# A change to a kernel

A Trainium2 kernel in raw Bass. Each change is traced through the code before it is run; then its result is given, and at the end why.

## The inputs

From the reference program:

~~~python
kernel_name = 'mk_conv_preact_d4_conv_nchw8_r4_8d78a8'
~~~

The reference program's inputs, by name, type and shape:

~~~text
x: float32 [4, 8, 256, 256]
L0_conv_weight: float32 [8, 8, 3, 3]
L0_conv_bias: float32 [8]
L1_conv_weight: float32 [8, 8, 3, 3]
L1_conv_bias: float32 [8]
L2_conv_w1: float32 [8, 256, 1024]
L2_conv_b1: float32 [8, 1024]
L2_conv_w2: float32 [8, 1024, 256]
L2_conv_b2: float32 [8, 256]
L3_conv_weight: float32 [8, 8, 3, 3]
L3_conv_bias: float32 [8]
~~~

## The kernel

This version passes the check below. Parts that the changes do not touch are left out, as marked.

~~~python
from contextlib import ExitStack
import concourse.bass as bass
from concourse import mybir
ALU = mybir.AluOpType
ACT = mybir.ActivationFunctionType
F32 = mybir.dt.float32
F16 = mybir.dt.float16
U32 = mybir.dt.uint32
ds = bass.ds
P = 128
NB, NC, NH, NW = 4, 8, 256, 256
R = 8
W2 = 2
HALF_P = NC * R
NT = NH // R
NJ = NW // W2
IMG = NT * NJ
CH = 512
NCH = IMG // CH
TC = CH // NJ
NPR = NCH // 2
QUAD = 4
NQ = NCH // QUAD
PITCH = NJ + 2
GROUP = 2 * R * W2
EPS = 1e-5
NE, NF = 8, 1024
LAST = NE - 2
ENDING = ((LAST, 0, LAST), (LAST + 1, 0, LAST + 1), (LAST, 1, LAST + 2), (LAST + 1, 1, LAST + 3))
FT = NF // P
DH = W2
NPAIR = NB // 2
NBLK = 2
TOK = NBLK * P
BLOCKS = 2 * NBLK
XS, WS, HS = 64.0, 256.0, 16.0
HK = 48
KH = HK + 1
ABOVE, BELOW, THIRD, DEAL = 0, 1, 2, 3
SIDE, EDGE, CWN = P, P + HALF_P, P + 2 * HALF_P
RING = 5
G_RING = 4
G2_BANK, TR_BANK, STAT_BANK, LAST_STAT_BANK = 4, 6, 5, 6
L3_BANKS = (1, 2, 3, 0, 7, 4, 5)
WARM_UP = 8
WARM_TILES = 14
THIRDS_BY_ACT = ((0, 0), (8, 0), (9, 0), (10, 0), (11, 0))
RSTD_STEPS = 3
HALO_HALF = 128
X0_CUTS = (0, 3, 5, 7, 8)
PRODUCTS = ((0, 0), (1, 0), (0, 1))
def pieces(g):
    if g == 0:
        return [(0, 1), (1, 1), (2, 2), (4, 1), (5, 1), (6, 2)]
    return [(0, 2), (2, 2), (4, 1), (5, 1), (6, 2)]
PIECES = [(g, i, n) for g in range(12) for i, n in pieces(g)]
PIECE_OF = {(g, i + k): m for m, (g, i, n) in enumerate(PIECES) for k in range(n)}
FIRST_PIECE = {g: PIECE_OF[g, 0] for g in range(12)}
ORDER = [("c", g, i) for g in range(8) for i in range(NCH)]
ORDER += [("y", b, i) for b in range(3) for i in range(NCH)]
ORDER += [("c", 8, i) for i in range(QUAD)] + [("y", 3, i) for i in range(QUAD)]
ORDER += [("c", 8, i) for i in range(QUAD, NCH)] + [("y", 3, i) for i in range(QUAD, NCH)]
ORDER += [("c", 9, i) for i in range(NCH)]
ORDER += [("c", g, i) for g in range(10, 12) for i in range(NCH)]
X_NEW_AT = {k: n + 1 for n, k in enumerate(ORDER)}
PREPARED = {(6, 0, 1): (0, 1), (6, QUAD, 0): (2, 3), (6, QUAD, 1): (4, 5),
            (7, 0, 0): (6, 7), (7, 0, 1): (8, 9), (7, QUAD, 0): (10, 11),
            (7, QUAD, 1): (12, 13, 14, 15)}
def stat_of_step(g):
    return g if g < 8 else g + 4
def image_of_step(g):
    return g % 4
SLOTS = 3
SLOT = [g % SLOTS for g in range(8)] + [g % SLOTS for g in range(4)]
HAD = [max((f for f in range(g) if SLOT[f] == SLOT[g]), default=None) for g in range(12)]
USES = [SLOT[:g].count(SLOT[g]) for g in range(12)]
def bass_program(nc, x, consts, ones, cw, w1, w2, yd, out):
    ctx = ExitStack()
    def at(name, offset, shape, dt):
        return nc.alloc_sbuf_tensor_at(name, shape, dt, offset=offset)
    def sem(name):
        return nc.alloc_semaphore(name)
    base = (nc.sbuf_base + 31) // 32 * 32
    X_OFF = base
    XY_OFF = X_OFF + NB * IMG * 4
    XN_OFF = XY_OFF + NB * IMG * 4
    XN_SLOT = 2 * NT * PITCH * 2
    HALO_OFF = XN_OFF + 2 * XN_SLOT
    CW_OFF = HALO_OFF + 2 * XN_SLOT
    SCR_OFF = CW_OFF + 3 * 2 * CWN * 2
    C_OFF = SCR_OFF + 2 * 2 * CH * 4
    X = at("X", X_OFF, [P, NB * IMG], F32)
    XT = at("XT", XY_OFF, [P, NB, DH, NE, 2, TOK], F16)
    YT = at("YT", XY_OFF, [P, NB, NBLK, NE, NW], F32)
    YX = at("YX", XY_OFF, [P, NB * IMG], F32)
    XN = [at(f"XN{s}", XN_OFF + s * XN_SLOT, [P, 2, NT, PITCH], F16) for s in range(2)]
    HALO = [at(f"HALO{s}", HALO_OFF + s * XN_SLOT, [P, 2, NT, PITCH], F16) for s in range(2)]
    THIRD_OFF = XY_OFF + 3 * IMG * 4 - 2 * XN_SLOT
    XN.append(at("XN2", THIRD_OFF, [P, 2, NT, PITCH], F16))
    HALO.append(at("HALO2", THIRD_OFF + XN_SLOT, [P, 2, NT, PITCH], F16))
    HID = [at(f"HID{p}", XN_OFF + p * XN_SLOT, [P, 2, FT, CH], F16) for p in range(NPAIR)]
    W1F = at("W1F", HALO_OFF, [P, DH * NF], F32)
    W1S = at("W1S", HALO_OFF + DH * NF * 4, [P, 2, DH * NF], F16)
    W2F = at("W2F", HALO_OFF + XN_SLOT, [P, FT * NW], F32)
    W2S = at("W2S", HALO_OFF + XN_SLOT + FT * NW * 4, [P, 2, FT * NW], F16)
    YL = at("YL", XY_OFF + 2 * IMG * 4, [P, BLOCKS, NW], F32)
    PRE = at("PRE", XY_OFF + 3 * IMG * 4, [P, NCH, CH], F32)
    PRE3 = at("PRE3", XN_OFF + XN_SLOT, [P, NCH, CH], F32)
    CWF = at("CWF", XY_OFF, [P, 3, CWN], F32)
    CWT = at("CWT", CW_OFF, [P, 2, 3, CWN], F16)
    SCR = at("SCR", SCR_OFF, [P, 2, 2 * CH], F32)
    o = C_OFF
    CONST = at("CONST", o, [P, 2 * P + FT * NE + NJ], F32); o += (2 * P + FT * NE + NJ) * 4
    ST = at("ST", o, [P, 4, NCH, 6], F32); o += 4 * NCH * 6 * 4
    MV = at("MV", o, [P, 16, 2], F32); o += 16 * 2 * 4
    SM = at("SM", o, [P, 16, 5], F32); o += 16 * 5 * 4
    SC = at("SC", o, [P, 16, 2], F32); o += 16 * 2 * 4
    RS = at("RS", o, [P, 8], F32); o += 32
    assert o <= nc.sbuf_usable_end, (o, nc.sbuf_usable_end)
    IDF, GRP, BT = CONST[:, 0:P], CONST[:, P:2 * P], CONST[:, 2 * P:2 * P + FT * NE]
    B2 = CONST[:, 2 * P + FT * NE:]
    HALF = RS[:, 2:3]
    PS = nc.alloc_psum_tensor("PS", [P, 8 * CH], F32)
    def bank(k, p0=0, p1=P):
        if isinstance(k, int):
            return PS[p0:p1, k * CH:(k + 1) * CH]
        return PS[p0:p1, ds(k * CH, CH)]
    def conv_bank(q):
        return q % RING if q < 8 * NCH else L3_BANKS[(q - 8 * NCH) % len(L3_BANKS)]
    def stat_psum(n, col):
        k = STAT_BANK if n < 12 else LAST_STAT_BANK
        return PS[:, k * CH + col:k * CH + col + 1]
    def pre(m):
        return PRE[:, m % NCH] if m < 3 * NCH else PRE3[:, m % NCH]
    def xt_part(m, part):
        b, t = m // NCH, m % NCH * TC
        return XT[:, b, :, :, part].rearrange("p w c (r t) -> p (w c) r t", r=R)[:, :, :, t:t + TC]
    def tr_bank(m):
        return bank(TR_BANK + m % 2).rearrange("p (t k r) -> p k r t", t=TC, r=R)
    def y_tokens(e, p, k):
        if isinstance(e, int):
            return YT[:, 2 * p + k // NBLK, k % NBLK, e]
        return YT[:, 2 * p + k // NBLK, k % NBLK, ds(e, 1)].rearrange("p e d -> p (e d)")
    def y_last(p, k):
        if p == 0:
            return SCR[:, k // 2, CH + k % 2 * NW:CH + (k % 2 + 1) * NW]
        return YL[:, k]
    def y_image(b):
        return YX[:, (0, 1, 0, 3)[b] * IMG:((0, 1, 0, 3)[b] + 1) * IMG]
    def y_chunk(b, i):
        return y_image(b)[:, i * CH:(i + 1) * CH]
    def load_outputs(queue, b, rows):
        queue.dma_start(y_image(b)[rows], yd[b][rows]).then_inc(y_in[b], 16)
    def load_first_experts(queue, b):
        for w in range(W2):
            load_outputs(queue, b, slice(w * HALF_P, (w + 1) * HALF_P - R))
    def load_last_expert(queue, b):
        for w in range(W2):
            load_outputs(queue, b, slice((w + 1) * HALF_P - R, (w + 1) * HALF_P))
    def x_chunk(b, i, n=1):
        return X[:, b * IMG + i * CH:b * IMG + (i + n) * CH]
    x0_in = [sem(f"x0_in{k}") for k in range(4)]
    x1_in = [sem(f"x1_in{k}") for k in range(2)]
# ... lines 164 to 195 left out
    g1_mm = sem("g1_mm")
    gelu_ok = sem("gelu_ok")
    hid_hi, hid_ok = sem("hid_hi"), sem("hid_ok")
    g2_mm = sem("g2_mm")
    yt_ok = sem("yt_ok")
# ... lines 201 to 204 left out
    def shifted_rows(queue, s, rows, src_rows, by, t0, nt, shift, signal):
        run = (nt - 1) * PITCH + NJ
        src = XN[s][src_rows].rearrange("p k t j -> p k (t j)")
        n = src.shape[0]
        dst = HALO[s][rows:rows + DEAL * (n - 1) + 1:DEAL].rearrange("p k t j -> p k (t j)")
        f = (t0 + by) * PITCH + 1 + shift
        queue.dma_start(dst[:, :, t0 * PITCH:t0 * PITCH + run], src[:, :, f:f + run]
                        ).then_inc(signal, 16)
    def neighbours(t0, t1):
        return ((0, R - 1, -1, max(t0, 1), t1), (1, 0, 1, t0, min(t1, NT - 1)))
    def halo_columns(queue, s, t0, t1, signal):
        for below, row, by, u0, u1 in neighbours(t0, t1):
            for half in range(2):
                shifted_rows(queue, s, half * HALF_P + (BELOW if below else ABOVE),
                             slice(row, P, R), by, u0, u1 - u0, 0, signal)
    def halo_thirds(queue, s, t0, t1, signal):
        for below, row, by, u0, u1 in neighbours(t0, t1):
            for half in range(2):
                w = 1 - half
                shifted_rows(queue, s, half * HALF_P + THIRD + DEAL * NC * below,
                             slice(w * HALF_P + row, (w + 1) * HALF_P, R),
                             by, u0, u1 - u0, -1 if w == 1 else 1, signal)
    block = ctx.enter_context(nc.Block())
    @block.sync
    def _(sp):
        def load_image(b, t0, t1, signal):
            sp.dma_start(X[:, b * IMG + t0 * NJ:b * IMG + t1 * NJ], x[b][:, t0 * NJ:t1 * NJ]
                         ).then_inc(signal, 16)
# ... lines 233 to 238 left out
        def halo_half(g, half):
# ... lines 240 to 242 left out
            if half == 0:
                if HAD[g] is not None:
                    sp.wait_ge(conv_mm, 2 * NCH * (HAD[g] + 1))
                sp.wait_ge(pads_ok[s], 1 if g < 8 else 2)
# ... lines 247 to 251 left out
        def halos(g):
            halo_half(g, 0)
            halo_half(g, 1)
        def store_tokens(src, b, k, e, signal):
            rows = yd[b].rearrange("(w c k r) (t j) -> c k (r t) w j", w=W2, c=NC, k=NBLK, j=NJ)
            dst = rows[e, k]
            sp.dma_start(dst, src.rearrange("p (w j) -> p w j", w=W2)).then_inc(signal, 16)
        def store_outputs(e, p, first):
            for k in range(BLOCKS):
                sp.wait_ge(yt_ok, first + k + 1)
                store_tokens(y_tokens(e, p, k), 2 * p + k // NBLK, k % NBLK, e, y_out[p])
        def store(b, first):
            for i in range(first, first + QUAD, 2):
                sp.wait_ge(x_new, X_NEW_AT["c", 8 + b, i + 1])
                sp.dma_start(out[b][:, i * CH:(i + 2) * CH], x_chunk(b, i, 2)
                             ).then_inc(out_done, 16)
        def store_last(n, k):
            p = ENDING[n][1]
            b = 2 * p + k // NBLK
            sp.wait_ge(yt_ok, BLOCKS * (NPAIR * LAST + n) + k + 1)
            store_tokens(y_last(p, k), b, k % NBLK, NE - 1, last_out[b])
        def load_ones(s):
            rows = HALO[s][HK:HK + HALF_P + 1:HALF_P, 0].rearrange("p t j -> p (t j)")
            sp.wait_ge(zero_ok[s], 4)
            sp.dma_start(rows, ones).then_inc(ones_in[s], 16)
        def load_w1(e):
            if e > 0:
                sp.wait_ge(w1_ok, e)
            sp.dma_start(W1F[:], w1[e if e < NE else e - 2]).then_inc(w1_in, 16)
        def load_w2(e):
            if e > 0:
                sp.wait_ge(w2_ok, e)
            sp.dma_start(W2F[:], w2[e if e < NE else e - 2]).then_inc(w2_in, 16)
# ... lines 285 to 330 left out
        for i in range(NCH):
            sp.wait_ge(x_new, X_NEW_AT["c", 11, i])
            sp.dma_start(out[NB - 1][:, i * CH:(i + 1) * CH], x_chunk(NB - 1, i)
                         ).then_inc(out_done, 16)
        sp.wait_ge(out_done, 16 * (NPR * (NB - 1) + NCH))
    @block.gpsimd
    def _(pool):
        def zero_halo(s, nth):
            for k, p0 in enumerate((0, HALF_P)):
                pool.memset(HALO[s][p0:p0 + HK, :, 0:NT:NT - 1], 0.0).then_inc(zero_ok[s], 1)
                pool.wait_ge(zero_ok[s], 2 * nth + k + 1)
        def zero_pads(s, nth):
            pool.memset(XN[s][:, :, :, 0:PITCH:PITCH - 1], 0.0).then_inc(pads_ok[s], 1)
            pool.wait_ge(pads_ok[s], nth + 1)
        def scale_and_bias(n):
            pool.wait_ge(var_ok, 2 * (n + 1))
            r0, t = RS[:, 0:1], RS[:, 1:2]
            pool.tensor_tensor(r0, SM[:, n, 2:3], HALF, ALU.pow).then_inc(rstd_ok, 1)
            pool.wait_ge(rstd_ok, RSTD_STEPS * n + 1)
            pool.tensor_scalar(t, r0, r0, SM[:, n, 4:5], ALU.mult, ALU.mult).then_inc(rstd_ok, 1)
            pool.wait_ge(rstd_ok, RSTD_STEPS * n + 2)
            pool.tensor_scalar(SC[:, n, 0:1], t, 1.5 * XS, r0, ALU.add, ALU.mult
                               ).then_inc(rstd_ok, 1)
            pool.wait_ge(rstd_ok, RSTD_STEPS * n + 3)
            pool.tensor_tensor(SC[:, n, 1:2], SM[:, n, 3:4], SC[:, n, 0:1], ALU.mult
                               ).then_inc(norm_ok, 1)
        def low_part(m):
            g, i, n = PIECES[m]
            s = SLOT[g]
            pool.wait_ge(xn_ok, m + 1)
            pool.wait_ge(hi_ok, m + 1)
            rows = slice(i * TC, (i + n) * TC)
            pool.tensor_tensor(XN[s][:, 1, rows, 1:NJ + 1],
                               SCR[:, m % 2, 0:n * CH].rearrange("p (t j) -> p t j", j=NJ),
                               XN[s][:, 0, rows, 1:NJ + 1], ALU.subtract).then_inc(lo_ok, 1)
        def low_parts(g, first=0, last=None):
            for k in range(len(pieces(g)))[first:last]:
                low_part(FIRST_PIECE[g] + k)
        def pre_chunk(m):
            b, j = m // NCH, m % NCH
            if NCH <= m < 3 * NCH:
                pool.wait_ge(pre_mm, m - NCH + 1)
            if m == 3 * NCH:
                pool.wait_ge(conv_mm, 2 * NCH * 8)
            pool.wait_ge(norm_ok, 8 + b + 1)
            pool.tensor_scalar(pre(m), x_chunk(b, j), SC[:, 8 + b, 0:1], SC[:, 8 + b, 1:2],
                               ALU.mult, ALU.add).then_inc(pre_ok, 1)
        pool.memset(HALF, -0.5).then_inc(half_ok, 1)
        pool.wait_ge(half_ok, 1)
# ... lines 380 to 383 left out
        pool.wait_ge(cw_whole, 1)
        pool.tensor_tensor(CWT[:, 1].rearrange("p l k -> p (l k)"), SCR[:, 0, 0:3 * CWN],
                           CWT[:, 0].rearrange("p l k -> p (l k)"), ALU.subtract
                           ).then_inc(cw_ok, 1)
# ... lines 388 to 406 left out
        pool.wait_ge(g1_mm, NE * NPAIR * FT)
        zero_halo(0, 1)
        scale_and_bias(12)
        low_parts(8)
        pool.wait_ge(g2_mm, BLOCKS * NPAIR * NE)
        zero_pads(1, 1)
        zero_halo(1, 1)
        scale_and_bias(13)
        low_parts(9)
        pool.wait_ge(x_new, X_NEW_AT["y", 2, NCH - 1])
        for b in range(2, NB):
            pool.wait_ge(last_out[b], 16 * NBLK)
        zero_halo(2, 1)
        zero_pads(2, 1)
        for g in range(10, 12):
            scale_and_bias(g + 4)
            low_parts(g)
    @block.scalar
    def _(act):
        act.dma_start(CONST[:], consts).then_inc(cst_in, 16)
        act.dma_start(CWF[:].rearrange("p l k -> p (l k)"), cw).then_inc(cw_in, 16)
        for s in range(SLOTS):
            rows = HALO[s][HK:HK + HALF_P + 1:HALF_P, 0].rearrange("p t j -> p (t j)")
            act.wait_ge(zero_ok[s], 2)
            act.dma_start(rows, ones).then_inc(ones_in[s], 16)
        act.wait_ge(half_ok, 1)
        act.activation(RS[:, 3:4], HALF, ACT.Gelu)
        def normalise_piece(m):
            g, i, n = PIECES[m]
            s, b, k = SLOT[g], image_of_step(g), stat_of_step(g)
            src = x_chunk(b, i, n)
            act.activation(XN[s][:, 0, i * TC:(i + n) * TC, 1:NJ + 1],
                           src.rearrange("p (t j) -> p t j", j=NJ), ACT.Identity,
                           bias=SC[:, k, 1:2], scale=SC[:, k, 0:1]).then_inc(hi_ok, 1)
            if m >= 2:
                act.wait_ge(lo_ok, m - 1)
            act.activation(SCR[:, m % 2, 0:n * CH], src, ACT.Identity,
                           bias=SC[:, k, 1:2], scale=SC[:, k, 0:1]).then_inc(xn_ok, 1)
        def slot_free(g):
            act.wait_ge(norm_ok, stat_of_step(g) + 1)
            if HAD[g] is not None:
                s, f = SLOT[g], HAD[g]
                act.wait_ge(conv_mm, 2 * NCH * (f + 1))
                act.wait_ge(halo_a[s], HALO_HALF * USES[g])
                act.wait_ge(halo_b[s], HALO_HALF * USES[g])
            if g == 8:
                act.wait_ge(hid_ok, NE * NPAIR * FT)
            if g in (8, 9):
                act.wait_ge(g2_mm, BLOCKS * (2 * LAST + g - 5))
            if g == 10:
                act.wait_ge(x_new, X_NEW_AT["y", 2, NCH - 1])
                for b in range(2, NB):
                    act.wait_ge(last_out[b], 16 * NBLK)
        def normalise(g):
            slot_free(g)
            for k in range(len(pieces(g))):
                normalise_piece(FIRST_PIECE[g] + k)
        def xt_high(m):
            act.wait_ge(pre_mm, m + 1)
            act.copy(xt_part(m, 0), tr_bank(m)).then_inc(xt_hi, 1)
        def split_high(src, dst, landed, made, e):
            act.wait_ge(landed, 16 * e + 16)
            act.activation(dst[:, 0], src[:], ACT.Copy, scale=WS).then_inc(made, 1)
        def gelu(e, ft, a):
            act.wait_ge(g1_mm, a + 1)
            act.activation(SCR[:, ft % 2, 0:CH], bank(ft % G_RING), ACT.Gelu,
                           bias=BT[:, ds(e * FT + ft, 1)], scale=1.0 / (XS * WS)
                           ).then_inc(gelu_ok, 1)
        def first_hidden():
            for ft in range(FT):
                if ft == 0:
                    act.wait_ge(lo_ok, FIRST_PIECE[8])
                elif ft >= 2:
                    act.wait_ge(hid_ok, ft - 1)
                gelu(0, ft, ft)
                xt_high(2 * NCH + ft)
                if ft == 3:
                    split_high(W2F, W2S, w2_in, w2_hi, 0)
        def hidden(e, p):
            for ft in range(FT):
                act.wait_ge(hid_ok, e * 16 + p * FT + (ft - 1))
                gelu(e, ft, e * 16 + p * FT + ft)
        def next_w1(e):
            act.wait_ge(g1_mm, e * 16)
            split_high(W1F, W1S, w1_in, w1_hi, e)
        def copy_out(to, k, done):
            act.wait_ge(g2_mm, done)
            act.activation(to, bank(G2_BANK + k % 2)[:, 0:NW], ACT.Copy,
                           scale=1.0 / (HS * WS)).then_inc(yt_ok, 1)
        def out_block(e, p, k):
            copy_out(y_tokens(e, p, k), k, e * (NPAIR * BLOCKS) + (p * BLOCKS + k + 1))
        def out_blocks(e):
            for p in range(NPAIR):
                for k in range(BLOCKS):
                    out_block(e, p, k)
        def ending_out(n, k):
            e, p, _ = ENDING[n]
            to = y_last(p, k) if e == NE - 1 else y_tokens(e, p, k)
            copy_out(to, k, BLOCKS * (2 * LAST + n) + k + 1)
        act.wait_ge(cw_in, 16)
        act.activation(CWT[:, 0], CWF[:], ACT.Copy, scale=WS).then_inc(cw_hi, 1)
        act.activation(SCR[:, 0, 0:3 * CWN], CWF[:].rearrange("p l k -> p (l k)"), ACT.Copy,
                       scale=WS).then_inc(cw_whole, 1)
        act.wait_ge(cst_in, 16)
        act.wait_ge(cw_ok, 1)
        slot_free(0)
        for k in range(5):
            normalise_piece(k)
        act.wait_ge(lo_ok, PIECE_OF[0, QUAD] + 1)
        halo_thirds(act, 0, 0, NT // 2, halo_a[0])
        normalise_piece(5)
        for g in range(1, 8):
            normalise(g)
        for m in range(2 * NCH):
            xt_high(m)
            if m == NCH + 1:
                split_high(W1F, W1S, w1_in, w1_hi, 0)
        first_hidden()
        for k, last in enumerate((1, 4, 6, NCH)):
            for j in range((0, 1, 4, 6)[k], last):
                xt_high(3 * NCH + j)
            out_block(0, 0, k)
        hidden(0, 1)
        next_w1(1)
        for k in range(BLOCKS):
            out_block(0, 1, k)
        def expert(e):
            act.wait_ge(g2_mm, e * (NPAIR * BLOCKS))
            split_high(W2F, W2S, w2_in, w2_hi, e)
            with act.Fori(0, NPAIR) as p:
                hidden(e, p)
        with act.Fori(1, LAST) as e:
            expert(e)
            next_w1(e + 1)
            out_blocks(e)
        def first_experts(b, p):
            if b != 2:
                act.wait_ge(g1_mm, 16 * LAST + FT * (2 * p + 2))
            act.wait_ge(y_out[p], 16 * BLOCKS * (NE - 1))
            load_first_experts(act, b)
        def ending_hidden(k):
            e, p, load = ENDING[k]
            act.wait_ge(g2_mm, BLOCKS * (2 * LAST + k))
            split_high(W2F, W2S, w2_in, w2_hi, load)
            for ft in range(FT):
                a = 16 * LAST + FT * k + ft
                act.wait_ge(hid_ok, a - 1)
                gelu(e, ft, a)
                if p == 1:
                    act.wait_ge(gelu_ok, a + 1)
                    act.activation(HID[k % 2][:, 0, ft], SCR[:, ft % 2, 0:CH], ACT.Copy, scale=HS
                                   ).then_inc(hid_hi, 1)
                if (k, ft) == (3, 3):
                    act.wait_ge(x_new, X_NEW_AT["y", 0, NCH - 1])
                    first_experts(2, 1)
            if k == 1:
                first_experts(0, 0)
                first_experts(1, 0)
            elif k == 3:
                first_experts(3, 1)
            if k + 1 < len(ENDING):
# ... lines 568 to 574 left out
        def thirds(g, half):
            s = SLOT[g]
            act.wait_ge(pads_ok[s], 2)
            act.wait_ge(zero_ok[s], 4)
            act.wait_ge(conv_mm, 2 * NCH * (HAD[g] + 1))
            act.wait_ge(lo_ok, PIECE_OF[g, NCH - 1 if half else QUAD] + 1)
            halo_thirds(act, s, half * NT // 2, (half + 1) * NT // 2, (halo_a, halo_b)[half][s])
# ... lines 582 to 599 left out
    def _(dve):
        bn_count = [0]
        def stats_chunk(n, src, slot):
            dve.bn_stats(ST[:, n % 4, slot], src).then_inc(bn_ok, 1)
            bn_count[0] += 1
        def aggregate(n):
            dve.wait_ge(bn_ok, bn_count[0])
            dve.bn_aggr(MV[:, n], ST[:, n % 4].rearrange("p c s -> p (c s)")
                        ).then_inc(mv_ok, 1)
        def deviation(n):
            dve.wait_ge(mean_mm, n + 1)
            mean = stat_psum(n, 0)
            dve.tensor_tensor(SM[:, n, 0:1], MV[:, n, 0:1], mean, ALU.subtract
                              ).then_inc(dev_ok, 1)
            dve.tensor_scalar(SM[:, n, 3:4], mean, -1.0, None, ALU.mult).then_inc(dev_ok, 1)
            dve.wait_ge(dev_ok, 2 * n + 2)
            dve.scalar_tensor_tensor(out=SM[:, n, 1:2], in0=SM[:, n, 0:1],
                                     scalar=SM[:, n, 0:1], in1=MV[:, n, 1:2],
                                     op0=ALU.mult, op1=ALU.add).then_inc(spread_ok, 1)
        def variance(n):
            dve.wait_ge(var_mm, n + 1)
            dve.tensor_scalar(SM[:, n, 2:3], stat_psum(n, 1), EPS, None, ALU.add
                              ).then_inc(var_ok, 1)
            dve.tensor_scalar(SM[:, n, 4:5], stat_psum(n, 1), EPS, -0.5 * XS, ALU.add, ALU.mult
                              ).then_inc(var_ok, 1)
        def input_stats(b, i):
            if b == 0:
                if i in X0_CUTS:
                    dve.wait_ge(x0_in[X0_CUTS.index(i)], 16)
            elif b == 1:
                dve.wait_ge(x1_in[i // 4], 16)
            else:
                dve.wait_ge(x2_in if b == 2 else x3_in, 16)
            stats_chunk(b, x_chunk(b, i), i)
        def conv_update(g, i):
            q, xc = NCH * g + i, x_chunk(image_of_step(g), i)
            dve.wait_ge(conv_mm, 4 * (q // 2 + 1))
            dve.scalar_tensor_tensor(out=xc, in0=bank(conv_bank(q)), scalar=1.0 / (XS * WS),
                                     in1=xc, op0=ALU.mult, op1=ALU.add).then_inc(x_new, 1)
        def conv_stats(g, i):
            dve.wait_ge(x_new, X_NEW_AT["c", g, i])
            stats_chunk(4 + g, x_chunk(image_of_step(g), i), i)
        def xt_low(m):
            dve.wait_ge(xt_hi, m + 1)
            dve.tensor_tensor(xt_part(m, 1), tr_bank(m), xt_part(m, 0), ALU.subtract
                              ).then_inc(xt_lo, 1)
        def add_outputs(b, i):
            if i == 0:
                dve.wait_ge(y_in[b], 16 * 2 * W2)
            xc = x_chunk(b, i)
            dve.tensor_tensor(xc, y_chunk(b, i), xc, ALU.add).then_inc(x_new, 1)
        def mlp_stats(b, i):
            dve.wait_ge(x_new, X_NEW_AT["y", b, i])
            stats_chunk(12 + b, x_chunk(b, i), i)
        def add_half(b, first):
            for i in range(first, first + QUAD):
                add_outputs(b, i)
            for i in range(first, first + QUAD):
                mlp_stats(b, i)
        def add_bias(e):
            for i in range(NCH):
                xc = X[:, ds(e * IMG - (IMG - i * CH), CH)].rearrange("p (t j) -> p t j", j=NJ)
                dve.tensor_tensor(xc, xc, B2.unsqueeze(1).broadcast_to([P, TC, NJ]), ALU.add
                                  ).then_inc(bias_ok, 1)
        def split_low(src, dst, landed, high, made, e):
            dve.wait_ge(landed, 16 * e + 16)
            dve.wait_ge(high, e + 1)
            dve.scalar_tensor_tensor(out=dst[:, 1], in0=src[:], scalar=WS, in1=dst[:, 0],
                                     op0=ALU.mult, op1=ALU.subtract).then_inc(made, 1)
        for i in range(NCH):
            input_stats(0, i)
        aggregate(0)
        deviation(0)
        variance(0)
        for i in range(NCH):
            input_stats(1, i)
        aggregate(1)
        for n in (1, 2):
            for i in range(NCH):
                input_stats(n + 1, i)
                if i == 0:
                    deviation(n)
                if i == 2:
                    variance(n)
            aggregate(n + 1)
        for g in range(8):
            for i in range(0, NCH, QUAD):
                for m in PREPARED.get((g, i, 0), ()):
                    xt_low(m)
                for k in range(QUAD):
                    conv_update(g, i + k)
                if i > 0:
                    variance(3 + g)
                for m in PREPARED.get((g, i, 1), ()):
                    xt_low(m)
                for k in range(QUAD):
                    conv_stats(g, i + k)
                if i == 0:
                    deviation(3 + g)
                if (g, i) == (7, 0):
                    split_low(W1F, W1S, w1_in, w1_hi, w1_ok, 0)
            aggregate(4 + g)
        def hidden(e, p, extra=None, first=False):
            if not first:
                dve.wait_ge(g2_mm, e * (NPAIR * BLOCKS) + (p * BLOCKS - BLOCKS))
            for ft in range(FT):
                a = e * 16 + (p * FT + ft)
                dve.wait_ge(gelu_ok, a + 1)
                dve.tensor_scalar(HID[p][:, 0, ft], SCR[:, ft % 2, 0:CH], HS, None, ALU.mult
                                  ).then_inc(hid_hi, 1)
                dve.wait_ge(hid_hi, a + 1)
                dve.scalar_tensor_tensor(out=HID[p][:, 1, ft], in0=SCR[:, ft % 2, 0:CH],
                                         scalar=HS, in1=HID[p][:, 0, ft], op0=ALU.mult,
                                         op1=ALU.subtract).then_inc(hid_ok, 1)
                if extra is not None:
                    extra(ft)
        def next_w1(e):
            split_low(W1F, W1S, w1_in, w1_hi, w1_ok, e)
        def w2_parts(e):
            split_low(W2F, W2S, w2_in, w2_hi, w2_ok, e)
        def in_first(ft):
            xt_low(2 * NCH + ft)
            if ft == 3:
                deviation(11)
            if ft == 5:
                variance(11)
                w2_parts(0)
        hidden(0, 0, in_first, first=True)
        for j in range(NCH):
            xt_low(3 * NCH + j)
        dve.wait_ge(pre_mm, NB * NCH)
        hidden(0, 1, first=True)
        next_w1(1)
        dve.wait_ge(pre_ok, NB * NCH)
        with dve.Fori(1, NB + 1) as e:
            w2_parts(e)
            for p in range(NPAIR):
                hidden(e, p)
            next_w1(e + 1)
            add_bias(e)
        w2_parts(NB + 1)
        for p in range(NPAIR):
            hidden(NB + 1, p)
        next_w1(NB + 2)
        def ending_hidden(k, extra=None):
            e, p, load = ENDING[k]
            dve.wait_ge(g2_mm, BLOCKS * (2 * LAST + k - 1))
            for ft in range(FT):
                a = 16 * LAST + FT * k + ft
                if p == 0:
                    dve.wait_ge(gelu_ok, a + 1)
                    dve.tensor_scalar(HID[k % 2][:, 0, ft], SCR[:, ft % 2, 0:CH], HS, None,
                                      ALU.mult).then_inc(hid_hi, 1)
                dve.wait_ge(hid_hi, a + 1)
                dve.scalar_tensor_tensor(out=HID[k % 2][:, 1, ft], in0=SCR[:, ft % 2, 0:CH],
                                         scalar=HS, in1=HID[k % 2][:, 0, ft], op0=ALU.mult,
                                         op1=ALU.subtract).then_inc(hid_ok, 1)
                if extra is not None:
                    extra(ft)
        def in_third(ft):
            if ft == 5:
                dve.wait_ge(bias_ok, NB * NCH)
            if ft >= 5:
                add_outputs(0, ft - 5)
        def in_fourth(ft):
            if ft == 0:
                deviation(12)
            if ft == 2:
                variance(12)
            if ft >= 2:
                add_outputs(1, ft - 2)
        for n in range(2):
            w2_parts(LAST + n)
            ending_hidden(n)
            next_w1(LAST + n + 1)
        w2_parts(LAST + 2)
        ending_hidden(2, in_third)
        next_w1(LAST + 3)
        for i in range(3, QUAD):
            add_outputs(0, i)
        for i in range(QUAD):
            mlp_stats(0, i)
        add_half(0, QUAD)
        aggregate(12)
        w2_parts(LAST + 3)
        ending_hidden(3, in_fourth)
        for i in range(6, NCH):
            add_outputs(1, i)
        for i in range(NCH):
            mlp_stats(1, i)
        aggregate(13)
        deviation(13)
        add_outputs(2, 0)
        add_outputs(2, 1)
        variance(13)
        add_outputs(2, 2)
        add_outputs(2, 3)
        for i in range(QUAD):
            mlp_stats(2, i)
        add_half(2, QUAD)
        aggregate(14)
        def last_updates(g, i, n):
            for k in range(QUAD):
                conv_update(g, i + k)
                if n is not None and k == 1:
                    deviation(n)
                if n is not None and k == 3:
                    variance(n)
        last_updates(8, 0, 14)
# ... lines 809 to 818 left out
    def _(pe):
        def group_mean(n):
            pe.wait_ge(mv_ok, n + 1)
            if n >= 1:
                pe.wait_ge(var_ok, 2 * n)
            pe.matmul(stat_psum(n, 0), GRP, MV[:, n, 0:1], start=True, stop=True
                      ).then_inc(mean_mm, 1)
        def group_variance(n):
            pe.wait_ge(spread_ok, n + 1)
            pe.matmul(stat_psum(n, 1), GRP, SM[:, n, 1:2], start=True, stop=True
                      ).then_inc(var_mm, 1)
        def centre(g, i):
            s, l, q = SLOT[g], g // 4, NCH * g + i
            tail = q - 8 * NCH
            if tail >= len(L3_BANKS):
                f = q - len(L3_BANKS)
                pe.wait_ge(x_new, X_NEW_AT["c", f // NCH, f % NCH])
            elif tail >= 0:
                pe.wait_ge(gelu_ok, NE * NPAIR * FT)
                if tail >= 5:
                    pe.wait_ge(yt_ok, NE * NPAIR * BLOCKS)
            elif q >= RING:
                pe.wait_ge(x_new, X_NEW_AT["c", (q - RING) // NCH, (q - RING) % NCH])
            to, rows = bank(conv_bank(q)), slice(i * TC, (i + 1) * TC)
            for n, (part, w) in enumerate(((0, 0), (0, 1), (1, 0))):
                if n == 0:
                    pe.wait_ge(hi_ok, PIECE_OF[g, i] + 1)
                if n == 2:
                    pe.wait_ge(lo_ok, PIECE_OF[g, i] + 1)
                pe.matmul(to, CWT[:, w, l, 0:P], XN[s][:, part, rows, 1:NJ + 1],
                          start=(n == 0), stop=False)
        def sides(g, i, part, w, signal=None):
            s, l, k = SLOT[g], g // 4, conv_bank(NCH * g + i)
            rows, last = slice(i * TC, (i + 1) * TC), signal is conv_mm
            odd = pe.matmul(bank(k, HALF_P, P), CWT[0:HALF_P, w, l, SIDE:EDGE],
                            XN[s][0:HALF_P, part, rows, 2:NJ + 2], start=False, stop=last)
            even = pe.matmul(bank(k, 0, HALF_P), CWT[HALF_P:P, w, l, SIDE:EDGE],
                             XN[s][HALF_P:P, part, rows, 0:NJ], start=False, stop=last)
            if signal is not None:
                even.then_inc(signal, 1)
                odd.then_inc(signal, 1)
        def halo(g, i, part, w, signal=None):
            s, l, k = SLOT[g], g // 4, conv_bank(NCH * g + i)
            rows, last = slice(i * TC, (i + 1) * TC), signal is conv_mm
            kh = KH if part == 0 else HK
            even = pe.matmul(bank(k, 0, HALF_P), CWT[0:kh, w, l, EDGE:CWN],
                             HALO[s][0:kh, part, rows, 0:NJ], start=False, stop=last)
            odd = pe.matmul(bank(k, HALF_P, P), CWT[HALF_P:HALF_P + kh, w, l, EDGE:CWN],
                            HALO[s][HALF_P:HALF_P + kh, part, rows, 0:NJ],
                            start=False, stop=last)
            if signal is not None:
                even.then_inc(signal, 1)
                odd.then_inc(signal, 1)
        def tiles(g, i0):
            arrived = halo_a if i0 == 0 else halo_b
            pe.wait_ge(arrived[SLOT[g]], HALO_HALF * (USES[g] + 1))
            crossed = 2 * (NCH * g + i0)
            for a, b, signal in ((0, 1, cross_mm), (2, 3, cross_mm),
                                 (1, 0, conv_mm), (3, 2, conv_mm)):
                if signal is conv_mm:
                    crossed += 4
                    pe.wait_ge(cross_mm, crossed)
                for n, (part, w) in enumerate(PRODUCTS):
                    sides(g, i0 + a, part, w, signal if n == 2 else None)
                    halo(g, i0 + b, part, w, signal if n == 2 else None)
        def before_step(g):
            if g == 0:
                pe.wait_ge(cw_ok, 1)
            pe.wait_ge(pads_ok[SLOT[g]], 1 if g < 8 else 2)
            pe.wait_ge(zero_ok[SLOT[g]], 2 if g < 8 else 4)
            pe.wait_ge(ones_in[SLOT[g]], 16 if g < 8 else 32)
        def pre_transposes(m):
            pe.wait_ge(pre_ok, m + 1)
            if m >= 2:
                pe.wait_ge(xt_lo, m - 1)
            to = bank(TR_BANK + m % 2)
            for t in range(TC):
                mm = pe.transpose(to[:, t * P:(t + 1) * P],
                                  pre(m)[:, t * NJ:(t + 1) * NJ], IDF)
            mm.then_inc(pre_mm, 1)
        def hidden(e, p, between=None, part_of_end=None):
            for ft in range(FT):
                if part_of_end is None:
                    a, load = e * 16 + (p * FT + ft), e
                else:
                    a, load = 16 * LAST + FT * part_of_end + ft, ENDING[part_of_end][2]
                if isinstance(e, int) and a < G_RING:
                    pe.wait_ge(x_new, X_NEW_AT["c", 7, NCH - G_RING + a])
                else:
                    pe.wait_ge(gelu_ok, a - (G_RING - 1))
                if ft == 0:
                    pe.wait_ge(w1_ok, load + 1)
                    if isinstance(e, int) and e == 0:
                        pe.wait_ge(xt_lo, 2 * NCH * (p + 1))
                n = 0
                for h in range(DH):
                    for part, w in ((0, 0), (1, 0), (0, 1)):
                        if isinstance(e, int):
                            rhs = XT[:, 2 * p:2 * p + 2, h, e, part]
                        else:
                            rhs = XT[:, 2 * p:2 * p + 2, h, ds(e, 1), part].rearrange(
                                "p b e k -> p b (e k)")
                        mm = pe.matmul(
                            bank(ft % G_RING),
                            W1S[:, w, h * NF + ft * P:h * NF + (ft + 1) * P],
                            rhs, start=(n == 0), stop=(n == 3 * DH - 1))
                        n += 1
                mm.then_inc(g1_mm, 1)
                if between is not None:
                    between(ft)
        def output(e, p, k, between=None, part_of_end=None):
            if part_of_end is None:
                done, ready = e * (NPAIR * BLOCKS) + (p * BLOCKS + k), e * 16 + p * FT
                load, slot = e, p
            else:
                done, ready = BLOCKS * (2 * LAST + part_of_end) + k, 16 * LAST + FT * part_of_end
                load, slot = ENDING[part_of_end][2], part_of_end % 2
            if isinstance(e, int) and BLOCKS * (NPAIR * e + p) + k < 2:
                pe.wait_ge(var_ok, 2 * 12)
            else:
                pe.wait_ge(yt_ok, done - 1)
            tokens = slice(k * P, (k + 1) * P)
            to = bank(G2_BANK + k % 2)
            for ft in range(FT):
                if k == 0:
                    pe.wait_ge(hid_ok, ready + (ft + 1))
                if ft == 0 and k == 0:
                    pe.wait_ge(w2_ok, load + 1)
                for part, w in PRODUCTS:
                    mm = pe.matmul(to[:, 0:NW], HID[slot][:, part, ft, tokens],
                                   W2S[:, w, ft * NW:(ft + 1) * NW],
                                   start=(ft == 0 and part == w),
                                   stop=(ft == FT - 1 and w == 1))
                if ft == FT - 1:
                    mm.then_inc(g2_mm, 1)
                if between is not None:
                    between(k * FT + ft)
        def expert(e):
            for p in range(NPAIR):
                hidden(e, p)
            for p in range(NPAIR):
                for k in range(BLOCKS):
                    output(e, p, k)
        pe.wait_ge(cst_in, 16)
        group_mean(0)
        group_variance(0)
        for _ in range(WARM_UP):
            pe.matmul(PS[:, 0:P], GRP, IDF, start=True, stop=True)
        for g in range(8):
            before_step(g)
            for i in range(0, NCH, QUAD):
                for k in range(QUAD):
                    centre(g, i + k)
                    if (g, i, k) in ((0, 0, 1), (0, 0, 3)):
                        group_mean((k + 1) // 2)
                        group_variance((k + 1) // 2)
                        for _ in range(WARM_TILES // 2):
                            pe.matmul(bank(TR_BANK), CWT[:, 0, 0, 0:P], XN[0][:, 0, 0:TC, 1:NJ + 1],
                                      start=True, stop=True)
                if i > 0:
                    group_mean(3 + g)
                for m in PREPARED.get((g, i, 0), ()):
                    pre_transposes(m)
                tiles(g, i)
                if i > 0:
                    group_variance(3 + g)
                for m in PREPARED.get((g, i, 1), ()):
                    pre_transposes(m)
        def in_first_hidden(ft):
            pre_transposes(2 * NCH + ft)
            if ft == 3:
                group_mean(11)
            if ft == 5:
                group_variance(11)
        def in_first_output(n):
            steps = [4, 8, 10, 14, 18, 20, 24, 26]
            if n in steps:
                pre_transposes(3 * NCH + steps.index(n))
        hidden(0, 0, in_first_hidden)
        for k in range(BLOCKS):
            output(0, 0, k, in_first_output)
        hidden(0, 1)
        for k in range(BLOCKS):
            output(0, 1, k)
        with pe.Fori(1, LAST) as e:
            expert(e)
        def in_fourth_hidden(ft):
            if ft == 1:
                group_mean(12)
            if ft == 3:
                group_variance(12)
        def in_fourth_output(n):
            if n == 3 * FT + 6:
                group_mean(13)
        for n, (e, p, _) in enumerate(ENDING):
            hidden(e, p, in_fourth_hidden if n == 3 else None, n)
            for k in range(BLOCKS):
                output(e, p, k, in_fourth_output if n == 3 else None, n)
        for g in range(8, 12):
            before_step(g)
            for i in range(0, NCH, QUAD):
                for k in range(QUAD):
                    if g < 10 and i + k == NCH - 1:
                        group_mean(g + 6)
                    centre(g, i + k)
                    if (g, i, k) == (8, 0, 0):
                        group_variance(13)
                if g < 10 and i > 0:
                    group_variance(g + 6)
                tiles(g, i)
    ctx.close()
CONVS = ("L0", "L1", "L3")
def conv_bands(np, weights, biases):
    bands = np.zeros((3, P, CWN), np.float32)
    for l in range(3):
        taps = weights[l].transpose(1, 2, 3, 0)
        centre = np.zeros((W2, NC, R, W2, NC, R), np.float32)
        side = np.zeros((W2, NC, R, NC, R), np.float32)
        for ro in range(R):
            for ri in range(max(0, ro - 1), min(R, ro + 2)):
                for wo in range(W2):
                    for wi in range(W2):
                        centre[wi, :, ri, wo, :, ro] = taps[:, ri - ro + 1, wi - wo + 1]
                side[0, :, ri, :, ro] = taps[:, ri - ro + 1, 2]
                side[1, :, ri, :, ro] = taps[:, ri - ro + 1, 0]
        edge = np.zeros((W2, HALF_P, NC, R), np.float32)
        for wo in range(W2):
            for below in range(2):
                ro, ky = (R - 1, 2) if below else (0, 0)
                for wi in range(W2):
                    r0 = (BELOW if below else ABOVE) + DEAL * NC * wi
                    edge[wo, r0:r0 + DEAL * NC:DEAL, :, ro] = taps[:, ky, wi - wo + 1]
                r0 = THIRD + DEAL * NC * below
                edge[wo, r0:r0 + DEAL * NC:DEAL, :, ro] = taps[:, ky, 2 * wo]
            edge[wo, HK] = biases[l][:, None]
        bands[l, :, 0:P] = centre.reshape(P, P)
        bands[l, :, SIDE:EDGE] = side.reshape(P, HALF_P)
        bands[l, :, EDGE:CWN] = edge.reshape(P, HALF_P)
    return bands.transpose(1, 0, 2).reshape(P, 3 * CWN)
def kernel(**inputs):
    import concourse.bacc as bacc
    import numpy as np
    from concourse.bass_utils import run_bass_kernel_spmd
    nc = bacc.Bacc("TRN2", target_bir_lowering=False, num_devices=1)
    given = {name: np.asarray(a) for name, a in inputs.items()}
    arrays = {}
    tiled = given["x"].reshape(NB, NC, NT, R, NJ, W2)
    arrays["x"] = tiled.transpose(0, 5, 1, 3, 2, 4).reshape(NB, P, IMG)
# ... lines 1067 to 1079 left out
    t = {name: nc.dram_tensor(name, a.shape, F16 if name == "ones" else F32,
                              kind="ExternalInput").ap() for name, a in arrays.items()}
    out = nc.dram_tensor("out", (NB, P, IMG), F32, kind="ExternalOutput").ap()
    yd = nc.dram_tensor("yd", (NB, P, IMG), F32, kind="Internal").ap()
# ... lines 1084 to 1088 left out
~~~

## The check

Each version is built for the chip and then run in the instruction-level simulator with its race detector on. The run must end, and the outputs must be finite and agree with the reference within bounds. A version can fail by a data race, a semaphore race, a deadlock, NaN or inf, wrong values, a read of memory that it has not written, or a refusal by the build. The simulator fills memory that was never written with NaN and refuses most reads of bytes that still belong to an earlier tile.

## Change 1, to the kernel above

~~~diff
--- before.py
+++ after.py
@@ -63,9 +63,9 @@
 ORDER += [("c", 9, i) for i in range(NCH)]
 ORDER += [("c", g, i) for g in range(10, 12) for i in range(NCH)]
 X_NEW_AT = {k: n + 1 for n, k in enumerate(ORDER)}
-PREPARED = {(6, 0, 1): (0, 1), (6, QUAD, 0): (2, 3), (6, QUAD, 1): (4, 5),
-            (7, 0, 0): (6, 7), (7, 0, 1): (8, 9), (7, QUAD, 0): (10, 11),
-            (7, QUAD, 1): (12, 13, 14, 15)}
+PREPARED = {(6, 0, 2): (0, 1), (6, QUAD, 1): (2, 3), (6, QUAD, 2): (4, 5),
+            (7, 0, 1): (6, 7), (7, 0, 2): (8, 9), (7, QUAD, 0): (10, 11),
+            (7, QUAD, 1): (12, 13), (7, QUAD, 2): (14, 15)}
 def stat_of_step(g):
     return g if g < 8 else g + 4
 def image_of_step(g):
@@ -479,8 +479,12 @@
                 elif ft >= 2:
                     act.wait_ge(hid_ok, ft - 1)
                 gelu(0, ft, ft)
+                if ft >= FT // 2:
+                    act.wait_ge(gelu_ok, ft + 1)
+                    act.activation(HID[0][:, 0, ft], SCR[:, ft % 2, 0:CH], ACT.Copy, scale=HS
+                                   ).then_inc(hid_hi, 1)
                 xt_high(2 * NCH + ft)
-                if ft == 3:
+                if ft == 1:
                     split_high(W2F, W2S, w2_in, w2_hi, 0)
         def hidden(e, p):
             for ft in range(FT):
@@ -684,29 +688,34 @@
             aggregate(n + 1)
         for g in range(8):
             for i in range(0, NCH, QUAD):
-                for m in PREPARED.get((g, i, 0), ()):
-                    xt_low(m)
+                for place in range(2):
+                    for m in PREPARED.get((g, i, place), ()):
+                        xt_low(m)
                 for k in range(QUAD):
                     conv_update(g, i + k)
                 if i > 0:
                     variance(3 + g)
-                for m in PREPARED.get((g, i, 1), ()):
+                elif g >= 6:
+                    deviation(3 + g)
+                for m in PREPARED.get((g, i, 2), ()):
                     xt_low(m)
-                for k in range(QUAD):
-                    conv_stats(g, i + k)
-                if i == 0:
-                    deviation(3 + g)
                 if (g, i) == (7, 0):
                     split_low(W1F, W1S, w1_in, w1_hi, w1_ok, 0)
+                else:
+                    for k in range(0 if g < 7 else -QUAD, QUAD):
+                        conv_stats(g, i + k)
+                if i == 0 and g < 6:
+                    deviation(3 + g)
             aggregate(4 + g)
         def hidden(e, p, extra=None, first=False):
             if not first:
                 dve.wait_ge(g2_mm, e * (NPAIR * BLOCKS) + (p * BLOCKS - BLOCKS))
             for ft in range(FT):
                 a = e * 16 + (p * FT + ft)
-                dve.wait_ge(gelu_ok, a + 1)
-                dve.tensor_scalar(HID[p][:, 0, ft], SCR[:, ft % 2, 0:CH], HS, None, ALU.mult
-                                  ).then_inc(hid_hi, 1)
+                if extra is None or ft < FT // 2:
+                    dve.wait_ge(gelu_ok, a + 1)
+                    dve.tensor_scalar(HID[p][:, 0, ft], SCR[:, ft % 2, 0:CH], HS, None, ALU.mult
+                                      ).then_inc(hid_hi, 1)
                 dve.wait_ge(hid_hi, a + 1)
                 dve.scalar_tensor_tensor(out=HID[p][:, 1, ft], in0=SCR[:, ft % 2, 0:CH],
                                          scalar=HS, in1=HID[p][:, 0, ft], op0=ALU.mult,
@@ -719,11 +728,12 @@
             split_low(W2F, W2S, w2_in, w2_hi, w2_ok, e)
         def in_first(ft):
             xt_low(2 * NCH + ft)
+            if ft == 2:
+                deviation(11)
             if ft == 3:
-                deviation(11)
-            if ft == 5:
+                w2_parts(0)
+            if ft == 4:
                 variance(11)
-                w2_parts(0)
         hidden(0, 0, in_first, first=True)
         for j in range(NCH):
             xt_low(3 * NCH + j)
@@ -969,6 +979,9 @@
             for i in range(0, NCH, QUAD):
                 for k in range(QUAD):
                     centre(g, i + k)
+                    if k == 1:
+                        for m in PREPARED.get((g, i, 0), ()):
+                            pre_transposes(m)
                     if (g, i, k) in ((0, 0, 1), (0, 0, 3)):
                         group_mean((k + 1) // 2)
                         group_variance((k + 1) // 2)
@@ -977,18 +990,18 @@
                                       start=True, stop=True)
                 if i > 0:
                     group_mean(3 + g)
-                for m in PREPARED.get((g, i, 0), ()):
+                for m in PREPARED.get((g, i, 1), ()):
                     pre_transposes(m)
                 tiles(g, i)
                 if i > 0:
                     group_variance(3 + g)
-                for m in PREPARED.get((g, i, 1), ()):
+                for m in PREPARED.get((g, i, 2), ()):
                     pre_transposes(m)
         def in_first_hidden(ft):
             pre_transposes(2 * NCH + ft)
-            if ft == 3:
+            if ft == 2:
                 group_mean(11)
-            if ft == 5:
+            if ft == 4:
                 group_variance(11)
         def in_first_output(n):
             steps = [4, 8, 10, 14, 18, 20, 24, 26]
~~~

### Trace

1. The hunks, in order.
- `PREPARED`: three places per half step (0, 1, 2). Transposes 0 to 15 are redistributed; (10, 11) stay place 0 of (7, QUAD).
- ACT `first_hidden`: for ft >= 4 the Scalar engine writes `HID[0][:, 0, ft]` and increments `hid_hi`; the W2 split moves from ft 3 to ft 1.
- DVE step loop: places 0 and 1 come before `conv_update`, place 2 after; `deviation(3 + g)` for g >= 6 moves ahead of place 2; the stats of (7, 0) are deferred to (7, QUAD), with `split_low` of W1 left at (7, 0).
- DVE `hidden`: the high part is skipped for ft >= 4 when `extra` is given.
- DVE `in_first`: `deviation(11)` at ft 2, `w2_parts(0)` at 3, `variance(11)` at 4.
- PE step loop: place 0 after `centre` k = 1, place 1 after `group_mean`, place 2 after `group_variance`.
- PE `in_first_hidden`: mean at ft 2, variance at ft 4.

2. Does the new table still cover every transpose once and in order? The places give 0,1 | 2,3 | 4,5 | 6,7 | 8,9 | 10,11 | 12,13 | 14,15. PE and DVE both visit keys in that order, so the banks 6 and 7 alternate as before, each transpose m waiting `xt_lo` >= m - 1. The table itself is consistent.

3. Does the earlier `deviation(9)` at (6, 0) block? DVE runs `conv_update(6, 0..3)`, then `deviation(9)`, which waits `mean_mm` >= 10. The means count 0, 1, 2, then one per step at i = 4 (`group_mean(3 + g)`), so value 10 is `group_mean(9)` at (6, 4). PE reaches it through these waits:
- Place 2 of (6, 0) runs transposes 0 and 1, which have no `xt_lo` wait.
- `centre(6, 4..7)` has q = 52 to 55 and needs updates of q - 5 = 47 to 50. DVE has issued those before the deviation.
- Place 0 of (6, 4) is empty.
- `group_mean(9)` needs `mv_ok` 10 (`aggregate(9)`, end of g = 5) and `var_ok` 18 (`variance(8)`, g = 5).

All are met, so g = 6 gets through. Its place 1 transposes 2 and 3 come after `group_mean(9)` and need `xt_lo` 1 and 2, supplied by `xt_low(0)` and `xt_low(1)` once the deviation finishes.

4. The same question for g = 7, where place 0 is not empty. The DVE order at (7, 0) is: `xt_low(6)`, `xt_low(7)` (place 1), `conv_update(7, 0..3)`, then `elif g >= 6: deviation(3 + g)`, that is `deviation(10)`, and only then place 2, `xt_low(8)` and `xt_low(9)`. At the deviation, `xt_lo` stands at 8. Its first line is `dve.wait_ge(mean_mm, n + 1)`, so it needs `mean_mm` >= 11.

The eleventh mean is `group_mean(10)`, issued by PE at (7, 4) after the whole k loop. Inside that loop, at k = 1, the new lines run `pre_transposes(m)` for `PREPARED[(7, QUAD, 0)]` = (10, 11). For m = 10 the line `pe.wait_ge(xt_lo, m - 1)` demands `xt_lo` >= 9, hence `xt_low(8)`.

5. Can anything else break that circle? `xt_lo` is incremented in the printed code only by DVE's `xt_low`, and `mean_mm` only by `group_mean`. A wait stands in its engine's instruction stream, so DVE cannot reach `xt_low(8)` past the `mean_mm` wait, and PE cannot reach `group_mean(10)` past the `xt_lo` wait. PE's reorder window, as the Trainium skill's TensorE page describes it, pulls weight loads forward and leaves matmuls in program order, so it does not move a mean over a blocked wait.

The mean counts once more: n = 0; n = 1 and 2 in step 0; n = 3 to 9 at i = 4 of g = 0 to 6. That is ten increments before (7, 4), and eleven are needed. The circle is:
- DVE `deviation(10)` waits for PE `group_mean(10)`.
- PE `pre_transposes(10)` ahead of it waits for DVE `xt_low(8)`.
- `xt_low(8)` lies behind `deviation(10)`.

It holds on every schedule. In the earlier order `deviation(10)` followed the `xt_low` calls of (7, 0), which is the order this change loses.

6. Does PE actually arrive there, or stop sooner? At (7, 0) place 1, transposes 6 and 7 need `xt_lo` 5 and 6, available from (6, 4) place 2 and (7, 0) place 1. Place 2, transposes 8 and 9, needs `xt_lo` 7 and 8, and both exist before the deviation. `centre(7, 4)` and `centre(7, 5)` need updates q = 55 and 56, also earlier on DVE. Both engines therefore reach their mutual waits.

7. The deferred stats: at (7, 4) the range -4 to 7 calls `conv_stats(7, 0..7)`, slots 0 to 7 of `ST[:, 11 % 4]`. Row 3 was last read by `aggregate(7)`, earlier on the same engine and followed by its `mv_ok` chain. Coverage is complete.

8. Is `hid_hi` still ordered now that two engines raise it in the first hidden pass? ACT at ft = 4 waits `hid_ok` >= 3, so DVE has finished ft = 2 only. `gelu(4)` needs `g1_mm` 5, whose PE path asks for `gelu_ok` 1, `pre_ok` 20, `xt_lo` 18 and `group_mean(11)`, none of them behind DVE's ft = 3 high part. ACT's increment may make `hid_hi` 4 before DVE's own, and DVE's `wait_ge(hid_hi, 4)` can be met by the wrong one. This is a second fault, of the semaphore-race kind, but it lies after step 7 of the convolution.

9. The moved W2 split: `w2_parts(0)` at DVE ft 3 waits `w2_hi` 1, raised by ACT at ft 1, with no DVE ft 3 work needed. `variance(11)` at ft 4 follows PE's `group_variance(11)` at ft 4, which needs `spread_ok` from ft 2. Neither adds a cycle.

10. Weighing: the hang at (7, 4) between PE and DVE is certain and is met before the first hidden pass begins, so the `hid_hi` race is never reached on those engines. The forecast is a deadlock in convolution step 7, with PE stopped on `xt_lo` >= 9 and DVE on `mean_mm` >= 11.

Verdict before the run: it deadlocks (chance of passing: 2 in 100).

### Result

The version deadlocked.

~~~text
DeadlockException: Deadlock detected!
simulate(): machine quiescent with 28 timeline(s) still parked — deadlock:
  core 0 I-1174: parked on SemWait { wait: SyncWait { sync_type: semaphore, id: 148, ant_name: Some("pre_mm"), wait_mode: sem_ge_imm, wait_value: Some(11), wait_reg: None }, receive_overhead_ns: 8 }
  core 0 I-2223: parked on SemWait { wait: SyncWait { sync_type: semaphore, id: 134, ant_name: Some("mean_mm"), wait_mode: sem_ge_imm, wait_value: Some(11), wait_reg: None }, receive_overhead_ns: 7 }
[cut]
~~~

## Trying a fix

Steps 4 and 5: `mean_mm` >= 11 is `deviation(10)`, `pre_mm` >= 11 is `xt_high(10)` behind transpose 10; PE's line is cut. The deviation belongs after place 2's `xt_low`, still ahead of the statistics. Step 8's `hid_hi` race needs ACT waiting for DVE's four increments.

~~~diff
--- before.py
+++ after.py
@@ -481,4 +481,5 @@
                 gelu(0, ft, ft)
                 if ft >= FT // 2:
+                    act.wait_ge(hid_hi, ft)
                     act.wait_ge(gelu_ok, ft + 1)
                     act.activation(HID[0][:, 0, ft], SCR[:, ft % 2, 0:CH], ACT.Copy, scale=HS
@@ -696,8 +697,8 @@
                 if i > 0:
                     variance(3 + g)
-                elif g >= 6:
-                    deviation(3 + g)
                 for m in PREPARED.get((g, i, 2), ()):
                     xt_low(m)
+                if i == 0 and g >= 6:
+                    deviation(3 + g)
                 if (g, i) == (7, 0):
                     split_low(W1F, W1S, w1_in, w1_hi, w1_ok, 0)
~~~

With `xt_low(8)` and `xt_low(9)` ahead of `deviation(10)`, `xt_lo` reaches 10, so transposes 10 and 11 and then `group_mean(10)` can run. At ft 4 the Scalar engine waits for `hid_hi` 4, which DVE raises after `gelu_ok` 4, already given, so no new circle arises and the early increment is ordered. The remaining risk is the W2 split at ft 1, whose load lies in left-out lines. A pass is likely. Chance of passing: 86 in 100.

The patched version passed the check.

The run confirms that the patched version completes without the circle or a reported race; neither hunk was tested alone, and it was not run on a chip. The patch cures both faults. It gives up the early place of `deviation(9)`, which was in no circle, and lets the Scalar engine's first high part wait for the Vector engine's fourth. At ft 5 to 7 the new wait counts the Scalar engine's own increments too. That the W2 load comes in time was a guess at left-out lines.

## Why change 1 failed

Each engine's waits stand in its program order, so a signal that lies behind a wait cannot help to satisfy it. Before the change, `deviation(3 + g)` followed the `xt_low` calls of its half step, which protected these lines.

The second fault has its own rule: where every increment adds one, as those of `hid_hi` do, an increment that a wait for at least a count did not count must be ordered after that wait, or after the increments which it counted. Before the change the Vector engine alone raised `hid_hi` in this pass, each time after its own previous wait. The line `act.wait_ge(hid_hi, ft)` at ft = 4 puts the Scalar engine's first increment after the four that the Vector engine's wait counts.

The Trainium skill's page on hangs names an unsatisfiable set of semaphore waits as a cause, so a chip would hang on the circle too (not run).

The trace in hindsight. The forecast was right, by the real cause; steps 4 and 5 decided it, and their counts hold.

Step 6 is false in "available from (6, 4) place 2 and (7, 0) place 1": `xt_lo` 5 and 6 come from `xt_low(4)` and `xt_low(5)`, both (6, 4) place 2.

Step 7 is false in "the range -4 to 7": `range(-QUAD, QUAD)` is -4 to 3, and with i = 4 gives chunks 0 to 7.

The second fault, step 8's `hid_hi` race, was not reached in the failing run. The code supports it, and the patched version closes it with `act.wait_ge(hid_hi, ft)`; no run showed the race by itself.

To carry over. When a wait is moved ahead of signalling work on one engine, or waiting work is moved ahead of a signal on another, list for each engine what stands before its wait and check that the signals do not lie behind one another's waits in a circle, at every trip that the move touches; a trip with an empty table entry shows nothing about the others.
